# A change to a kernel

A Trainium2 kernel in raw Bass. Each change is traced through the code before it is run; then its result is given, and at the end why.

## The inputs

The reference program's inputs, by name, type and shape:

~~~text
x: float32 [8, 32, 512, 512]
L0_conv_finsler_params: float32 [32, 6]
L1_conv_w_ck: float32 [1, 32]
L1_conv_b_ck: float32 [1]
L1_conv_w_cq: float32 [32, 32]
L1_conv_b_cq: float32 [32]
L1_conv_w_sk: float32 [32, 32]
L1_conv_b_sk: float32 [32]
L1_conv_w_sq: float32 [32, 32]
L1_conv_b_sq: float32 [32]
L1_conv_w_f: float32 [32, 64]
L1_conv_b_f: float32 [32]
~~~

## The kernel

This version passes the check below. Parts that the changes do not touch are left out, as marked.

~~~python
from contextlib import ExitStack
import numpy as np
import concourse.bass as bass
from concourse import mybir
ALU = mybir.AluOpType
ACT = mybir.ActivationFunctionType
F32 = mybir.dt.float32
BF16 = mybir.dt.bfloat16
I32 = mybir.dt.int32
AX_X = mybir.AxisListType.X
RMAX = bass.bass_isa.ReduceOp.max
B, C, H, W = 8, 32, 512, 512
HW = H * W
P = 128
PAIRS = B // 2
R = 5
KS = 2 * R + 1
TAPS = KS * KS - 1
QUARTERS = 4
BANDS = P // (2 * QUARTERS)
TR, TC = H // BANDS, W // QUARTERS
HR, HC = TR + 2 * R, TC + 2 * R
BLK = TR * TC
XLEN = HR * HC + 12
CENTRE = R * HC + R
GC = 16
EPS = 1e-5
NEG = -1e30
ALPHA = 0.65
# ... lines 30 to 38 stand in the diff
OFFS = 24.0
KCAP = 16.5
AT = 4096
# ... lines 42 to 45 left out
BW = 32
MT = AT // BW
QB = TAPS // QUARTERS
CONSTS = 2 + 5 * 4 + 2 * 4 + 3 * 4 + 2
_W = dict(ident=P, same=P, qfold=P, bd=P, img=2, fold=32, sel=8 * P, iota=TAPS, radial=TAPS, offq=QB)
# ... lines 51 to 55 left out
def shape_constants():
# ... lines 57 to 75 left out
    off = (yy + R) * HC + xx + R
# ... lines 77 to 82 left out
def build(nc, x, fp, w_ck, b_ck, w_cq, b_cq, w_sk, b_sk, w_sq, b_sq, w_f, b_f, cst_d, basis_d, tie_d, out):
    x1_d = nc.dram_tensor("x1_scratch", [B, C, H, W], F32, kind="Internal").ap()
    ktab_d = nc.dram_tensor("ktab_scratch", [C, 2 * TAPS], F32, kind="Internal").ap()
    otab_d = nc.dram_tensor("otab_scratch", [C, TAPS], I32, kind="Internal").ap()
    with ExitStack() as ctx:
        def sb(name, shape, dt=F32):
            return ctx.enter_context(nc.sbuf_tensor(name, shape, dt))
        def sem(name):
            return ctx.enter_context(nc.semaphore(name))
        xt = [sb(f"xt{s}", [P, XLEN]) for s in range(2)]
        accf = sb("acc_first", [P, BLK])
        acc = [sb(f"acc{s}", [P, BLK]) for s in range(2)]
        junk = sb("junk", [P, HR // 2 * HC], BF16)
        pst = sb("stat_tile", [P, BLK])
# ... lines 97 to 114 left out
        pacc = sb("pacc", [P, 2, 3])
# ... lines 116 to 118 left out
        px = [sb(f"px{i}", [P, C]) for i in range(2)]
        p1 = [sb(f"p1{i}", [P, C]) for i in range(2)]
        csum = sb("csum", [P, C, 2])
        atab = sb("atab", [P, 8, 8])
        tb = sb("tb", [P, 4, C])
        tb4 = sb("tb4", [P, 4, QUARTERS, C])
        cols = sb("cols", [P, 4, 2])
        st = sb("st", [P, 8, C])
        wf = sb("weights", [P, 9, P])
        wsq, wcq, wf1, wf2, wck, wckp, ipw, wtmp = (wf[:, i, :] for i in range(8))
        wv, wa, wb = (sb(n, [P, P]) for n in ("wv", "wa", "wb"))
        bcol = sb("bcol", [P, 5])
        ones = sb("ones", [P, P])
# ... lines 132 to 144 left out
        pp = sb("pp", [32, BW])
        (W_SUM, W_NORM, W_INV, W_ALPHA, W_IALPHA, W_IDEN, WS_SUM, RM, BIASV, BIASZ, SKSUM, ASUM, ZC, KP, UC,
         REL, GATE, RG, R5, BIASO, TMP, WCOL, WRC, C_EK) = range(24)
        def cc(i):
            return col[:, i:i + 1]
        def const(name):
            return cst[:, CO[name][0]:CO[name][1]]
        ident = const("ident")
        sel = const("sel").rearrange("p (k m) -> p k m", k=8)
        ps_mix = ctx.enter_context(nc.psum_tensor("ps_mix", [P, CH], F32))
        ps_y = ctx.enter_context(nc.psum_tensor("ps_y", [P, CH], F32))
        ps_g = ctx.enter_context(nc.psum_tensor("ps_g", [P, CH], F32))
        ps_col = ctx.enter_context(nc.psum_tensor("ps_col", [P, 512], F32))
        ps_t = ctx.enter_context(nc.psum_tensor("ps_t", [P, 512], F32))
        small = ps_t[:, P:512]
# ... lines 160 to 170 left out
        tap_done = sem("tap_done")
        junk_w = sem("junk_w")
        sums_in = sem("sums_in")
# ... lines 174 to 177 left out
        mix_out = sem("mix_out")
        xs_step = sem("xs_step")
        csum_ready = sem("csum_ready")
# ... lines 181 to 186 stand in the diff
        at_in = [sem(f"at_in{s}") for s in range(2)]
        at_free = [sem(f"at_free{s}") for s in range(2)]
        z_ready = sem("z_ready")
# ... lines 190 to 196 left out
        wj_set = sem("wj_set")
        out_st = [sem(f"out_st{s}") for s in range(2)]
        to_pe = sem("to_pe")
        to_act = sem("to_act")
        to_pool = sem("to_pool")
        pe_small = sem("pe_small")
        act_small = sem("act_small")
        dve_small = sem("dve_small")
# ... lines 205 to 212 stand in the diff
            eng.wait_ge(semaphore, value)
            eng.sem_inc(passed, 1)
        def schedule():
            for g in range(PAIRS + 1):
                for blk in range(4):
                    yield g, blk
        def halo_loads(eng, g, c, s):
            X = xt[s][:, 0:HR * HC].rearrange("p (r c) -> p r c", c=HC)
            img = x.rearrange("b c h w -> c b h w")
            for q in range(QUARTERS):
# ... lines 223 to 226 left out
                src = img[bass.ds(c, 1), 2 * g:2 * g + 2, :, :]
                p0 = 32 * q
                eng.dma_start(X[p0:p0 + 2, R:HR, lo:hi],
                              src[0, :, 0:TR + R, col0:col0 + n]).then_inc(x_in[s], 16)
                for m in range(2):
                    base = src[0, m, TR - R:TR - R + HR, col0:col0 + n]
                    mid = bass.AP(base.tensor, base.offset, [[TR * W, BANDS - 2], [W, HR], [1, n]])
# ... lines 234 to 243 stand in the diff
            base = a[b].rearrange("c h w -> c (h w)")[:, bass.ds(t * AT, AT)]
            return bass.AP(base.tensor, base.offset, [[HW // QUARTERS, QUARTERS], [HW, C], [1, AT]])
        @block.sync
        def _(sp):
            for s in from_one:
                sp.sem_inc(s, 1)
            sp.dma_start(cst[:, :], cst_d).then_inc(const_in, 16)
            sp.dma_start(basis[:, :], basis_d).then_inc(const_in, 16)
            for i, (w, lo) in enumerate(((w_sq, 0), (w_cq, 0), (w_f, 0), (w_f, 32), (w_sk, 0))):
                for q in range(QUARTERS):
                    sp.dma_start(wraw[:, i, 32 * q:32 * q + 32], w[:, lo:lo + 32]).then_inc(const_in, 16)
            with nc.allow_non_contiguous_dma("a few hundred elements, once"):
                for q in range(QUARTERS):
                    sp.dma_start(wckr[:, 32 * q:32 * q + 32], w_ck).then_inc(const_in, 16)
                    sp.dma_start(fpt[:, 32 * q:32 * q + 32], fp.rearrange("c k -> k c")).then_inc(const_in, 16)
                for i, b in enumerate((b_sq, b_cq, b_f)):
                    for q in range(4):
                        sp.dma_start(bcol[32 * q:32 * q + 32, i:i + 1],
                                     b.rearrange("(c a) -> c a", a=1)).then_inc(const_in, 16)
                sp.dma_start(bcol[:, 3:4], bass.AP(b_ck.tensor, b_ck.offset, [[0, P], [1, 1]])).then_inc(const_in, 16)
                sp.dma_start(bcol[0:32, 4:5], b_sk.rearrange("(c a) -> c a", a=1)).then_inc(const_in, 16)
            sp.dma_start(accf[:, 0:QB * TAPS], tie_d).then_inc(tie_in, 16)
# ... lines 266 to 278 stand in the diff
                img, phase = divmod(blk, 2)
                if g > 0 and blk == 0:
                    for s in range(2):
                        sp.wait_ge(x1_st[s], STORES * (C // 2) * g + 1)
                def attention_loads(i, u, g=g, blk=blk, img=img, phase=phase):
                    k = 2 * i + u
                    ls = ((g - 1) * 4 + blk) * 8 + k
                    stored = ((g - 1) * 2 + img) * 8 + (k if phase == 1 else 0)
                    for s in range(2):
                        sp.wait_ge(at_free[s], ls + 1)
                        sp.wait_ge(out_st[s], 16 * stored + 1)
                        sp.dma_start(at[s][:, :], tile_of(x1_d, 2 * (g - 1) + img, 2 * k + s)).then_inc(at_in[s], 16)
                def body(i, u, g=g, blk=blk):
                    if g == PAIRS:
                        attention_loads(i, u)
                        return
                    i2 = 4 * blk + i
                    c = 2 * i2 + u
                    sp.wait_ge(x_free[u], g * (C // 2) + i2 + 1)
                    krs = bass.AP(ktab_d.tensor, 0, [[2 * TAPS, C], [1, 2 * TAPS]])[bass.ds(c, 1), :]
                    sp.dma_start(krow[:, u, :], bass.AP(krs.tensor, krs.offset, [[0, P], [1, 2 * TAPS]])
                                 ).then_inc(row_in[u], 16)
                    sp.dma_start(orow[:, u, :], otab_d[bass.ds(c, 1), :]).then_inc(row_in[u], 16)
                    halo_loads(sp, g, c, u)
# ... lines 303 to 309 stand in the diff
            pool.memset(ones[:, :], 1.0).then_inc(filled, 1)
            pool.memset(xt[0][:, :], NEG).then_inc(filled, 1)
            pool.memset(xt[1][:, :], NEG).then_inc(filled, 1)
            pool.memset(cc(C_EK), -2.0 * OFFS).then_inc(filled, 1)
            to_pool_n = 0
            for g, blk in schedule():
                img, phase = divmod(blk, 2)
# ... lines 317 to 328 stand in the diff
                    if g < PAIRS:
                        own_wait(pool, cur_free[u], g * (C // 2) + i2 + 1)
                        pool.tensor_copy(cur[:, u, :], stat[:, bass.ds(c, 1), :].rearrange("p a k -> p (a k)")
# ... lines 332 to 337 stand in the diff
                        b = 2 * (g - 1) + img
                        if phase == 1:
                            kb = ((g - 1) * 2 + img) * 8 + k
                            own_wait(pool, g_ready, 8 * kb + 1)
                            pool.tensor_copy(selk[:, u, :], sel[:, bass.ds(k, 1), :].rearrange("p a m -> p (a m)")
                                             ).then_inc(selk_set, 1)
                    if g < PAIRS:
                        own_wait(pool, sums_in, n + 1 + 1)
                        pool.tensor_tensor(bnd[:, 0:2], ex[:, u, 0:4:2], ex[:, u, 1:4:2], ALU.add).then_inc(bnd_step, 1)
                        own_wait(pool, bnd_step, 4 * n + 1)
                        pool.tensor_scalar(bnd[:, 2:4], bnd[:, 0:2], 1e-37, 1.01, ALU.add, ALU.mult
                                           ).then_inc(bnd_step, 2)
                        own_wait(pool, bnd_step, 4 * n + 3)
                        pool.tensor_tensor(bnd[:, 0:1], bnd[:, 2:3], bnd[:, 3:4], ALU.mult).then_inc(bnd_step, 1)
                        own_wait(pool, counted, n + 1)
                        pool.partition_all_reduce(cntm[:, :], cntp[:, u:u + 1], P, RMAX).then_inc(cnt_step, 1)
                        own_wait(pool, cnt_step, 2 * n + 1)
                        pool.tensor_copy(cnt[:, u:u + 1], cntm[0:1, :]).then_inc(cnt_step, 1)
                    if g > 0 and phase == 0:
                        ka = ((g - 1) * 2 + img) * 8 + k
# ... lines 358 to 364 stand in the diff
            for s in range(2):
# ... lines 366 to 371 stand in the diff
                act_in += 1
                act.wait_ge(to_act, act_in)
                A(out_, in_, fn, **kw).then_inc(act_small, 1)
            act.wait_ge(pe_small, 1)
            A(kk[:, :], small[:, 0:TAPS], ACT.Exp, scale=-E_EXP).then_inc(act_small, 1)
            act.wait_ge(filled, 4)
            act_in += 1
            act.wait_ge(to_act, act_in)
# ... lines 380 to 417 stand in the diff
                    k = 2 * i + u
                    ls = ((g - 1) * 4 + blk) * 8 + k
                    def exp_sum(j, src, scale, bias, col_):
                        act.wait_ge(junk_w, 6 * n + j + 1)
                        ins = A(junk[:, 0:src.shape[1]], src, ACT.Exp, scale=cur[:, u, scale:scale + 1],
                                bias=cur[:, u, bias:bias + 1], accum_out=ex[:, u, col_:col_ + 1])
                        ins.then_inc(junk_w, 1)
                        return ins
                    def y_evac(e):
                        s = e // NCH
                        act.wait_ge(y_ready, 8 * ls + e + 1)
                        if phase == 0:
                            A(ps_y[:, :], ps_y[:, :], ACT.Square, bias=cc(BIASV),
                              accum_out=yacc[:, u, e:e + 1]).then_inc(y_out, 1)
                        else:
                            A(at[s][:, e % NCH * CH:(e % NCH + 1) * CH], ps_y[:, :], ACT.Identity,
                              bias=cc(BIASO)).then_inc(y_out, 1)
                    if g < PAIRS:
                        act.wait_ge(cur_set, n + 1)
                        act.wait_ge(x_in[u], LOADS * (g * (C // 2) + i2 + 1))
# ... lines 438 to 443 stand in the diff
                        act.wait_ge(y_out, 8 * ls + NCH + 1)
# ... lines 445 to 456 stand in the diff
                        act.wait_ge(y_out, 8 * ls + 2 * NCH + 1)
                        act.sem_inc(at_free[1], 1)
                        act.dma_start(tile_of(out, 2 * (g - 1) + img, 2 * k + 1), at[1][:, :]
                                      ).then_inc(out_st[1], 16)
                    if g > 0 and phase == 0:
                        ka = ((g - 1) * 2 + img) * 8 + k
                        act.wait_ge(a_kept, ka + 1)
                        for s in range(2):
                            act.wait_ge(z_ready, 2 * ka + s + 1)
                            A(gates[:, bass.ds((2 * k + s) * MT, MT)], ps_t[:, 0:MT], ACT.Tanh, scale=0.5,
                              bias=cc(BIASZ)).then_inc(z_out, 1)
                            for e in range(NCH * s, NCH * s + NCH):
                                y_evac(e)
# ... lines 470 to 476 stand in the diff
                            A(acc[u][:, e * CH:(e + 1) * CH], ps_mix[:, :], ACT.Identity, bias=cur[:, u, 2:3],
                              accum_out=xacc[:, u, e:e + 1]).then_inc(mix_out, 1)
                        act.wait_ge(mix_out, 4 * n + 4 + 1)
                        act.sem_inc(cur_free[u], 1)
                        dst = x1_d.rearrange("b c h w -> c b h w")[bass.ds(c, 1), 2 * g:2 * g + 2, :, :]
                        for q in range(QUARTERS):
                            for m in range(2):
                                act.dma_start(dst[0, m, :, q * TC:(q + 1) * TC].rearrange("(b r) c -> b r c", r=TR),
                                              acc[u][32 * q + m:32 * q + 32:2, :].rearrange("p (r c) -> p r c", c=TC)
                                              ).then_inc(x1_st[u], 16)
                        A(xacc[:, u, 0:4], xacc[:, u, 0:4],
                          ACT.Identity, scale=-1.0 / BLK, accum_out=xacc[:, u, 5:6]).then_inc(xs_step, 1)
                        act.wait_ge(xs_step, 4 * n + 1 + 1)
                        for j in range(2):
                            act.wait_ge(junk_w, 6 * n + 4 + j + 1)
                            A(junk[:, 0:BLK // 2], acc[u][:, j * BLK // 2:(j + 1) * BLK // 2], ACT.Square,
                              bias=xacc[:, u, 5:6], accum_out=xacc[:, u, j:j + 1]).then_inc(junk_w, 1)
                        act.wait_ge(junk_w, 6 * n + 6 + 1)
                        A(xacc[:, u, 0:2], xacc[:, u, 0:2], ACT.Identity, accum_out=xacc[:, u, 7:8]
                          ).then_inc(xs_step, 1)
                        own_wait(act, xs_step, 4 * n + 2 + 1)
                        for f in range(2):
                            A(p1[f][:, bass.ds(c, 1)], xacc[:, u, 5 + 2 * f:6 + 2 * f], ACT.Identity
                              ).then_inc(xs_step, 1)
                        own_wait(act, csum_ready, n + 1 + 1)
# ... lines 502 to 508 stand in the diff
        def _(pe):
            M = nc.tensor.matmul
# ... lines 511 to 513 left out
            def wait_operands():
                nonlocal ins
                ins += 1
                pe.wait_ge(to_pe, ins)
# ... lines 518 to 521 left out
            M(small[:, 0:TAPS], fpt[:, :], basis[:, :], start=True, stop=True).then_inc(pe_small, 1)
            wait_operands()
            M(small[0:32, 0:2 * TAPS], const("fold"), sums[:, :], start=True, stop=True).then_inc(pe_small, 1)
            for i in range(4):
                wait_operands()
                M(small[:, 0:P], wraw[:, i, :], rep(ident[0:32, 0:32]), start=True, stop=True
                  ).then_inc(pe_small, 1)
            wait_operands()
            M(small[:, 0:P], wckr[:, :], ones[0:1, :], start=True, stop=True).then_inc(pe_small, 1)
            wait_operands()
            M(small[:, 0:1], wck, ones[:, 0:1], start=True, stop=True)
            M(small[:, 1:2], wck, cc(WCOL), start=True, stop=True)
            M(small[0:32, 2:3], wraw[:, 4, 0:32], ones[0:32, 0:1], start=True, stop=True).then_inc(pe_small, 1)
            def stats():
                for _ in range(2):
                    wait_operands()
# ... lines 538 to 576 stand in the diff
                            pe.wait_ge(z_out, 2 * ka + s + 1)
                            pe.wait_ge(at_in[s], 16 * (ls + 1))
                            runs = at[s][:, :].rearrange("p (m j) -> p j m", j=BW)
                            for j in range(BW):
                                last = M(ps_t[:, 0:MT], wj[:, j, :], runs[:, j, :], start=(j == 0), stop=(j == BW - 1))
                            last.then_inc(z_ready, 1)
                            for e in range(NCH * s, NCH * s + NCH):
                                pe.wait_ge(y_out, 8 * ls + e + 1)
                                for h in range(2):
                                    lo = e % NCH * CH + 512 * h
                                    last = M(ps_y[:, 512 * h:512 * h + 512], wv[:, :], at[s][:, lo:lo + 512],
                                             start=True, stop=True)
                                last.then_inc(y_ready, 1)
                    if g > 0 and phase == 1:
                        kb = ((g - 1) * 2 + img) * 8 + k
                        def spread(e):
                            q = e // 2
                            pe.wait_ge(gx_ready, 8 * kb + e + 1)
                            for h in range(2):
                                lo = e % 2 * CH + 512 * h
                                last = M(ps_g[:, 512 * h:512 * h + 512], selk[32 * q:32 * q + 32, u, :],
                                         gates[32 * q:32 * q + 32, lo:lo + 512], start=True, stop=True)
                            last.then_inc(g_ready, 1)
                        pe.wait_ge(selk_set, kb + 1)
                        spread(0)
                        for e in range(2 * NCH):
# ... lines 603 to 608 left out
                            for h in range(2):
# ... lines 610 to 612 left out
                                last = M(yh, wb[:, :], gx[:, e % 2, 512 * h:512 * h + 512], start=False, stop=True)
                            last.then_inc(y_ready, 1)
                    if g < PAIRS:
                        pe.wait_ge(diag_set, n + 1)
                        pe.wait_ge(tap_done, TAPS * (n + 1) + 1)
                        X = xt[u][:, 0:HR * HC].rearrange("p (r c) -> p r c", c=HC)
                        for e in range(NCH):
                            pe.wait_ge(mix_out, 4 * n + e + 1)
                            for h in range(2):
                                r0 = (e * CH + 512 * h) // TC
                                mh = ps_mix[:, 512 * h:512 * h + 512]
                                M(mh, ident, X[:, R + r0:R + r0 + 512 // TC, R:R + TC], start=True, stop=False)
                                last = M(mh, diag[:, u, :], acc[u][:, r0 * TC:r0 * TC + 512], start=False, stop=True)
                            last.then_inc(mix_ready, 1)
                        pe.wait_ge(mix_ready, 4 * n + 4)
                        pe.sem_inc(x_free[u], 1)
                        pe.wait_ge(csum_out, n + 1)
                        pe.wait_ge(mix_out, 4 * n + 4 + 1)
                        for r in range(TR):
# ... lines 632 to 638 stand in the diff
            links = 0
            pe_n = 0
            act_n = 0
            def link(i):
                nonlocal links
# ... lines 644 to 646 left out
            def from_pe():
                nonlocal pe_n
                pe_n += 1
                dve.wait_ge(pe_small, pe_n)
# ... lines 651 to 695 left out
            dve.sem_inc(to_act, 1)
# ... lines 697 to 711 left out
            dve.sem_inc(to_act, 1)
# ... lines 713 to 723 left out
            def stats(nmean, sq):
                ts(st[:, 0, :], nmean[:, :], -float(BLK), None, ALU.mult)
                dve.sem_inc(to_pe, 1)
                from_pe()
                link(V.tensor_copy(st[:, 2, :], small[:, 0:C]))
                def grouped(out_, in_, scale, bias):
                    pair = in_.rearrange("p (g a) -> p g a", a=2)
                    tt(st[:, 5, 0:GC], pair[:, :, 0], pair[:, :, 1], ALU.add)
                    ts(out_.rearrange("p (g a) -> p g a", a=2), st[:, 5, 0:GC].unsqueeze(2).to_broadcast([P, GC, 2]),
                       scale, bias, ALU.mult, ALU.add)
                grouped(st[:, 1, :], st[:, 2, :], 0.5 / HW, 0.0)
                stt(st[:, 3, :], nmean[:, :], 1.0, st[:, 1, :], ALU.mult, ALU.add)
                stt(st[:, 4, :], st[:, 3, :], float(BLK), st[:, 3, :], ALU.mult, ALU.mult)
                tt(st[:, 0, :], st[:, 4, :], sq[:, :], ALU.add)
                dve.sem_inc(to_pe, 1)
                from_pe()
                link(V.tensor_copy(st[:, 7, :], small[:, 0:C]))
                grouped(st[:, 4, :], st[:, 7, :], 0.5 / HW, EPS)
                dve.sem_inc(to_act, 1)
                from_act()
                link(V.reciprocal(st[:, 6, :], st[:, 5, :]))
                tt(st[:, 6, :], st[:, 6, :], st[:, 4, :], ALU.mult)
                tt(st[:, 3, :], st[:, 6, :], st[:, 5, :], ALU.add)
                ts(st[:, 3, :], st[:, 3, :], 0.5, None, ALU.mult)
                link(V.reciprocal(st[:, 6, :], st[:, 3, :]))
            def prepare_pair():
# ... lines 750 to 759 left out
                dve.sem_inc(to_act, 1)
            def prepare_attention():
                stats(p1[0], p1[1])
                link(V.tensor_copy(tb[:, 0, :], st[:, 1, :]))
                link(V.tensor_copy(tb[:, 1, :], st[:, 6, :]))
                stt(st[:, 4, :], st[:, 1, :], -float(HW), st[:, 2, :], ALU.mult, ALU.add)
                tt(tb[:, 3, :], st[:, 4, :], st[:, 6, :], ALU.mult)
                tt(st[:, 4, :], st[:, 7, :], st[:, 6, :], ALU.mult)
                tt(tb[:, 2, :], st[:, 4, :], st[:, 6, :], ALU.mult)
                for q in range(QUARTERS):
                    link(V.tensor_copy(tb4[:, :, q, :], tb[:, :, :]))
                dve.sem_inc(to_pe, 1)
                from_pe()
                link(V.tensor_copy(cols[:, :, :].rearrange("p a b -> p (a b)"), small[:, 0:8]))
                link(V.tensor_copy(classes[:, :, :].rearrange("p a b -> p (a b)"), small[0:32, 32:96]))
            def prepare_gates(img):
                m, r = cols[:, 0, img:img + 1], cols[:, 1, img:img + 1]
                ts(wv[:, :], ipw, r, None, ALU.mult)
                tt(cc(RM), r, m, ALU.mult)
                dve.sem_inc(to_pe, 1)
                from_pe()
                ts(cc(BIASV), small[:, 0:1], -1.0, None, ALU.mult)
                tt(cc(BIASZ), bcol[:, 0:1], small[:, 1:2], ALU.subtract)
                ts(cc(TMP), m, float(HW // BW), None, ALU.mult)
                tt(cc(WRC)[0:32], cc(WS_SUM)[0:32], r[0:32], ALU.mult)
                ts(pp[:, :], classes[:, img, :], cc(TMP)[0:32], cc(WRC)[0:32], ALU.subtract, ALU.mult)
                ts(cc(TMP)[0:32], bcol[0:32, 4:5], float(HW // BW), None, ALU.mult)
                ts(pp[:, :], pp[:, :], cc(TMP)[0:32], None, ALU.add)
                dve.sem_inc(to_pe, 1)
                from_pe()
                ts(skb[:, :], small[:, 0:BW], 1.0 / HW, None, ALU.mult)
                link(V.tensor_reduce(cc(SKSUM), skb[:, :], AX_X, ALU.add))
                ts(skr[:, :], skb[:, :], r, None, ALU.mult)
                dve.sem_inc(to_pool, 1)
                ts(cc(BIASZ), cc(BIASZ), cc(SKSUM), 0.5, ALU.mult, ALU.mult)
                dve.sem_inc(to_act, 1)
            def prepare_output(g, img):
                m, r = cols[:, 0, img:img + 1], cols[:, 1, img:img + 1]
                b2, sh = cols[:, 2, img:img + 1], cols[:, 3, img:img + 1]
                dve.wait_ge(a_kept, 8 * (2 * (g - 1) + img + 1) + 1)
                dve.wait_ge(y_out, 8 * (8 * (4 * (g - 1) + 2 * img + 1)) + 1)
                link(V.tensor_reduce(cc(ASUM), atab[:, :, :].rearrange("p a b -> p (a b)"), AX_X, ALU.add))
                dve.sem_inc(to_pe, 1)
                from_pe()
                tt(cc(ZC), small[:, 0:1], b2, ALU.subtract)
                ts(cc(ZC), cc(ZC), 0.5, None, ALU.mult)
                dve.sem_inc(to_pe, 1)
                from_pe()
                tt(cc(KP), small[:, 0:1], cc(W_IDEN), ALU.mult)
                stt(cc(UC), cc(KP), -0.5, cc(ZC), ALU.mult, ALU.add)
                tt(cc(UC), cc(UC), cc(W_IALPHA), ALU.mult)
                stt(cc(UC), sh, bcol[:, 3:4], cc(UC), ALU.mult, ALU.add)
                dve.sem_inc(to_pe, 1)
                from_pe()
                stt(cc(TMP), bcol[:, 3:4], float(HW), small[:, 1:2], ALU.mult, ALU.add)
                tt(cc(TMP), cc(TMP), bcol[:, 1:2], ALU.mult)
                tt(cc(REL), small[:, 0:1], cc(TMP), ALU.add)
                dve.sem_inc(to_act, 1)
                from_act()
                ts(cc(GATE), cc(GATE), -0.5, 0.5, ALU.mult, ALU.add)
                tt(cc(RG), cc(GATE), r, ALU.mult)
                ts(cc(R5), r, 0.5, None, ALU.mult)
                ts(wtmp, wf2, cc(R5), None, ALU.mult)
                stt(wa[:, :], wf1, cc(RG), wtmp, ALU.mult, ALU.add)
                tt(wa[:, :], wa[:, :], ident, ALU.add)
                ts(wb[:, :], wtmp, -1.0, None, ALU.mult)
                dve.sem_inc(to_pe, 1)
                from_pe()
                tt(cc(TMP), bcol[:, 2:3], m, ALU.add)
                tt(cc(BIASO), cc(TMP), small[:, 0:1], ALU.subtract)
# ... lines 830 to 847 stand in the diff
                    ls = ((g - 1) * 4 + blk) * 8 + k
                    kb = ((g - 1) * 2 + img) * 8 + k
                    def gate_chunk(e):
# ... lines 851 to 853 left out
                            dve.wait_ge(y_ready, 8 * ls + e - 1)
                        dve.wait_ge(g_ready, 8 * kb + e + 1 + 1)
                        V.scalar_tensor_tensor(gx[:, e % 2, :], at[e // NCH][:, e % NCH * CH:(e % NCH + 1) * CH],
# ... lines 857 to 862 stand in the diff
                        return
                    def shifted(off):
                        return xt[u][:, bass.ds(off, TR * HC)].rearrange("p (r c) -> p r c", c=HC)[:, :, 0:TC]
                    def block_of(a):
                        return a[:, :].rearrange("p (r c) -> p r c", c=TC)
                    def offsets(t0, count):
                        return nc.values_load_multi_w_load_instructions(
                            orow[0:1, u, bass.ds(t0, count)], engines=[mybir.EngineType.DVE], min_val=0,
                            max_val=2 * R * HC + 2 * R,
                            skip_runtime_bounds_check_because="a permutation of the table of offsets")[1]
                    dve.wait_ge(row_in[u], 32 * (g * (C // 2) + i2 + 1))
# ... lines 874 to 893 stand in the diff
                            dve.wait_ge(bnd_step, 4 * n + 4)
                            V.tensor_scalar(flag[:, :], krow[:, u, TAPS:2 * TAPS], bnd[:, 0:1], 0.0, ALU.is_lt, ALU.add,
                                            accum_out=cntp[:, u:u + 1]).then_inc(counted, 1)
                    own_wait(dve, cnt_step, 2 * n + 2)
                    need = dve.value_load(cnt[0:1, u:u + 1], min_val=0, max_val=TAPS)
                    def tap_groups(lo, hi):
                        with dve.Fori(lo, hi) as grp:
                            t0 = FIXED + grp * GRP
                            with dve.If(t0 < need):
                                off = offsets(t0, GRP)
                                for j in range(GRP):
                                    def tap(j=j):
                                        dve.wait_ge(tap_done, TAPS * n + t0 + j + 1)
                                        V.scalar_tensor_tensor(
                                            block_of(acc[u]), shifted(off[j]), pen[:, u, bass.ds(t0 + j, 1)],
                                            block_of(acc[u]), ALU.subtract, ALU.max).then_inc(tap_done, 1)
# ... lines 910 to 914 left out
                                    with dve.Else():
                                        dve.sem_inc(tap_done, 1)
                            with dve.Else():
                                dve.sem_inc(tap_done, GRP)
                    tap_groups(0, NEAR)
                    with dve.If(FIXED + NEAR * GRP < need):
# ... lines 921 to 927 stand in the diff
    import concourse.bacc as _bacc
    from concourse.bass_utils import run_bass_kernel_spmd as _run
# ... lines 930 to 935 left out
    args.append(nc.dram_tensor("out_0", (B, C, H, W), F32, kind="ExternalOutput").ap())
# ... lines 937 to 939 left out
~~~

## The check

Each version is built for the chip and then run in the instruction-level simulator with its race detector on. The run must end, and the outputs must be finite and agree with the reference within bounds. A version can fail by a data race, a semaphore race, a deadlock, NaN or inf, wrong values, a read of memory that it has not written, or a refusal by the build. The simulator fills memory that was never written with NaN and refuses most reads of bytes that still belong to an earlier tile.

## Change 1, to the kernel above

~~~diff
--- before.py
+++ after.py
@@ -30,9 +30,9 @@
 E_EXP = 2.0 * ALPHA / (2.0 * ALPHA - 1.0)
 NU = (2.0 * ALPHA - 1.0) * (2.0 * ALPHA) ** (-E_EXP)
 FIRST = 8
-FIXED = 12
+FIXED = 16
 COUNT_AT = 9
-GRP = 9
+GRP = 8
 NEAR = 5
 GROUPS = (TAPS - FIXED) // GRP
 BETA = 8.0
@@ -181,6 +181,9 @@
         csum_out = sem("csum_out")
         acc_free = [sem(f"acc_free{s}") for s in range(2)]
         x1_st = [sem(f"x1_st{s}") for s in range(2)]
+        pre = (pst, acc[0])
+        pre_in = [sem(f"pre_in{s}") for s in range(2)]
+        pre_free = [sem(f"pre_free{s}") for s in range(2)]
         pst_in = sem("pst_in")
         pst_free = sem("pst_free")
         ps_step = sem("ps_step")
@@ -205,8 +208,11 @@
         passed = sem("passed")
         tabs_small = sem("tabs_small")
         block = ctx.enter_context(nc.Block())
-        def loop(eng, count, body):
-            with eng.Fori(0, count // 2) as i:
+        def loop(eng, count, body, hook=None):
+            if hook is not None:
+                body(0, 0, hook)
+                body(0, 1)
+            with eng.Fori(0 if hook is None else 1, count // 2) as i:
                 for u in range(2):
                     body(i, u)
         def own_wait(eng, semaphore, value):
@@ -234,10 +240,10 @@
                     eng.dma_start(X[p0 + 2 + m:p0 + 30:2, :, lo:hi], mid).then_inc(x_in[s], 16)
                 eng.dma_start(X[p0 + 30:p0 + 32, 0:TR + R, lo:hi],
                               src[0, :, H - TR - R:H, col0:col0 + n]).then_inc(x_in[s], 16)
-        def stat_load(eng, g, c):
+        def stat_load(eng, g, c, dst, landed):
             base = x.rearrange("b c h w -> c b (h w)")[bass.ds(c, 1), 2 * g:2 * g + 2, 0:BLK]
             src = bass.AP(base.tensor, base.offset, [[BLK, HW // BLK], [C * HW, 2], [1, BLK]])
-            eng.dma_start(pst[:, :], src).then_inc(pst_in, 16)
+            eng.dma_start(dst[:, :], src).then_inc(landed, 16)
         from_one = (tap_done, sums_in, csum_out, csum_ready, xs_step, junk_w, mix_out, y_out, z_out, gx_ready, a_kept,
                     g_ready, x1_st[0], x1_st[1], out_st[0], out_st[1])
         def tile_of(a, b, t):
@@ -266,13 +272,10 @@
             sp.wait_ge(tabs_small, 2)
             sp.dma_start(ktab_d, krow_o[:, :]).then_inc(tabs_out, 16)
             sp.dma_start(otab_d, orow_o[:, :]).then_inc(tabs_out, 16)
-            def stat_step(g):
-                def body(i2, u):
-                    n = g * C + 2 * i2 + u
-                    sp.wait_ge(pst_free, n + 1)
-                    stat_load(sp, g, 2 * i2 + u)
-                return body
-            loop(sp, C, stat_step(0))
+            def first_stat(i, u):
+                sp.wait_ge(pre_free[u], i + 1)
+                stat_load(sp, 0, 2 * i + u, pre[u], pre_in[u])
+            loop(sp, C, first_stat)
             sp.wait_ge(tabs_out, 32)
             sp.wait_ge(filled, 4)
             for g, blk in schedule():
@@ -303,7 +306,8 @@
                     if g > 0:
                         attention_loads(i, u)
                     if g + 1 < PAIRS:
-                        stat_step(g + 1)(i2, u)
+                        sp.wait_ge(pst_free, g * C + 2 * i2 + u + 1)
+                        stat_load(sp, g + 1, 2 * i2 + u, pst, pst_in)
                 loop(sp, 8, body)
         @block.gpsimd
         def _(pool):
@@ -317,12 +321,13 @@
                 if blk == 0 and g < PAIRS:
                     to_pool_n += 1
                     pool.wait_ge(to_pool, to_pool_n)
-                if g > 0 and phase == 0:
+                def keys():
+                    nonlocal to_pool_n
                     to_pool_n += 1
                     pool.wait_ge(to_pool, to_pool_n)
                     pool.tensor_tensor(wj[:, :, :], wsq.unsqueeze(1).to_broadcast([P, BW, P]),
                                        skr[:, :].unsqueeze(2).to_broadcast([P, BW, P]), ALU.mult).then_inc(wj_set, 1)
-                def body(i, u, g=g, blk=blk, img=img, phase=phase):
+                def body(i, u, hook=None, g=g, blk=blk, img=img, phase=phase):
                     i2 = 4 * blk + i
                     n = g * C + 2 * i2 + u
                     c = 2 * i2 + u
@@ -332,6 +337,8 @@
                                          ).then_inc(cur_set, 1)
                         own_wait(pool, cur_set, n + 1)
                         pool.tensor_scalar(diag[:, u, :], ident, cur[:, u, 1:2], None, ALU.mult).then_inc(diag_set, 1)
+                    if hook:
+                        hook()
                     if g > 0:
                         k = 2 * i + u
                         ls = ((g - 1) * 4 + blk) * 8 + k
@@ -358,7 +365,7 @@
                         own_wait(pool, y_out, 8 * ls + 8 + 1)
                         pool.tensor_copy(atab[:, bass.ds(k, 1), :].rearrange("p a k -> p (a k)"), yacc[:, u, :]
                                          ).then_inc(a_kept, 1)
-                loop(pool, 8, body)
+                loop(pool, 8, body, keys if g > 0 and phase == 0 else None)
         @block.scalar
         def _(act):
             A = nc.scalar.activation
@@ -366,6 +373,8 @@
                 act.sem_inc(cur_free[s], 1)
                 act.sem_inc(acc_free[s], 1)
             act.sem_inc(pst_free, 1)
+            for s in range(2):
+                act.sem_inc(pre_free[s], 1)
             act_in = 0
             def small_fn(out_, in_, fn, **kw):
                 nonlocal act_in
@@ -380,38 +389,34 @@
             A(krow_o[:, TAPS:2 * TAPS], krow_o[:, TAPS:2 * TAPS], ACT.Exp, scale=BETA,
               bias=col[0:32, C_EK:C_EK + 1]).then_inc(tabs_small, 1)
             small_fn(cc(W_NORM), cc(W_NORM), ACT.Sqrt)
-            def stat_tile(g):
-                def body(i2, u):
-                    n = g * C + 2 * i2 + u
-                    act.wait_ge(pst_in, 16 * n + 16)
-                    A(pst[:, :], pst[:, :], ACT.Identity, scale=-1.0 / BLK, accum_out=pacc[:, u, 1:2]
-                      ).then_inc(ps_step, 1)
-                    act.wait_ge(ps_step, 3 * n + 1)
-                    A(pst[:, :], pst[:, :], ACT.Square, scale=-float(BLK), bias=pacc[:, u, 1:2],
-                      accum_out=pacc[:, u, 2:3]).then_inc(ps_step, 1)
-                    own_wait(act, ps_step, 3 * n + 2)
-                    act.sem_inc(pst_free, 1)
-                    for f in range(2):
-                        last = A(px[f][:, bass.ds(2 * i2 + u, 1)], pacc[:, u, f + 1:f + 2], ACT.Identity)
-                    last.then_inc(ps_step, 1)
-                return body
-            loop(act, C, stat_tile(0))
+            def stat_tile(n, c, u, buf, landed, loads, freed):
+                act.wait_ge(landed, 16 * loads)
+                A(buf[:, :], buf[:, :], ACT.Identity, scale=-1.0 / BLK, accum_out=pacc[:, u, 1:2]
+                  ).then_inc(ps_step, 1)
+                act.wait_ge(ps_step, 3 * n + 1)
+                A(buf[:, :], buf[:, :], ACT.Square, scale=-float(BLK), bias=pacc[:, u, 1:2],
+                  accum_out=pacc[:, u, 2:3]).then_inc(ps_step, 1)
+                own_wait(act, ps_step, 3 * n + 2)
+                act.sem_inc(freed, 1)
+                for f in range(2):
+                    last = A(px[f][:, bass.ds(c, 1)], pacc[:, u, f + 1:f + 2], ACT.Identity)
+                last.then_inc(ps_step, 1)
+            loop(act, C, lambda i, u: stat_tile(2 * i + u, 2 * i + u, u, pre[u], pre_in[u], i + 1, pre_free[u]))
             for g, blk in schedule():
                 img, phase = divmod(blk, 2)
-                if blk == 0 and g > 0:
-                    small_fn(st[:, 5, :], st[:, 4, :], ACT.Sqrt)
                 if blk == 0 and g < PAIRS:
                     small_fn(st[:, 5, :], st[:, 4, :], ACT.Sqrt)
                     act_in += 1
                     act.wait_ge(to_act, act_in)
-                if g > 0 and phase == 0:
+                def prepare(blk=blk, phase=phase):
+                    nonlocal act_in
+                    if blk == 0:
+                        small_fn(st[:, 5, :], st[:, 4, :], ACT.Sqrt)
+                    if phase == 1:
+                        small_fn(cc(GATE), cc(REL), ACT.Tanh, scale=0.5)
                     act_in += 1
                     act.wait_ge(to_act, act_in)
-                if g > 0 and phase == 1:
-                    small_fn(cc(GATE), cc(REL), ACT.Tanh, scale=0.5)
-                    act_in += 1
-                    act.wait_ge(to_act, act_in)
-                def body(i, u, g=g, blk=blk, img=img, phase=phase):
+                def body(i, u, hook=None, g=g, blk=blk, img=img, phase=phase):
                     i2 = 4 * blk + i
                     n = g * C + 2 * i2 + u
                     c = 2 * i2 + u
@@ -438,6 +443,14 @@
                         half = HR // 2 * HC
                         exp_sum(0, xt[u][:, 0:half], 3, 4, 0)
                         exp_sum(1, xt[u][:, half:2 * half], 3, 4, 1)
+                    if g < PAIRS:
+                        act.wait_ge(tap_done, TAPS * n + FIRST + 1)
+                        exp_sum(2, accf[:, 0:BLK // 2], 5, 6, 2)
+                        exp_sum(3, accf[:, BLK // 2:BLK], 5, 6, 3)
+                        act.wait_ge(junk_w, 6 * n + 4 + 1)
+                        act.sem_inc(sums_in, 1)
+                    if hook:
+                        hook()
                     if g > 0 and phase == 1:
                         for e in range(NCH):
                             y_evac(e)
@@ -445,12 +458,6 @@
                         act.sem_inc(at_free[0], 1)
                         act.dma_start(tile_of(out, 2 * (g - 1) + img, 2 * k + 0), at[0][:, :]
                                       ).then_inc(out_st[0], 16)
-                    if g < PAIRS:
-                        act.wait_ge(tap_done, TAPS * n + FIRST + 1)
-                        exp_sum(2, accf[:, 0:BLK // 2], 5, 6, 2)
-                        exp_sum(3, accf[:, BLK // 2:BLK], 5, 6, 3)
-                        act.wait_ge(junk_w, 6 * n + 4 + 1)
-                        act.sem_inc(sums_in, 1)
                     if g > 0 and phase == 1:
                         for e in range(NCH, 2 * NCH):
                             y_evac(e)
@@ -470,7 +477,7 @@
                             act.wait_ge(y_out, 8 * ls + 4 * s + 4 + 1)
                             act.sem_inc(at_free[s], 1)
                     if g < PAIRS - 1:
-                        stat_tile(g + 1)(i2, u)
+                        stat_tile(n + C, c, u, pst, pst_in, n + 1, pst_free)
                     if g < PAIRS:
                         for e in range(NCH):
                             act.wait_ge(mix_ready, 4 * n + e + 1)
@@ -502,7 +509,7 @@
                         A(csum[:, bass.ds(c, 1), :].rearrange("p a k -> p (a k)"), ps_col[:, 0:2], ACT.Identity
                           ).then_inc(csum_out, 1)
                         act.sem_inc(acc_free[u], 1)
-                loop(act, 8, body)
+                loop(act, 8, body, prepare if g > 0 else None)
             for s in range(2):
                 act.wait_ge(out_st[s], 16 * 8 * B + 1)
         @block.tensor
@@ -538,39 +545,42 @@
                     M(small[:, 0:C], const("same"), st[:, 0, :], start=True, stop=True).then_inc(pe_small, 1)
             for g, blk in schedule():
                 img, phase = divmod(blk, 2)
-                if blk == 0 and g > 0:
-                    stats()
-                    wait_operands()
-                    for f in range(4):
-                        last = M(small[:, 2 * f:2 * f + 2], tb4[:, f, :, :].rearrange("p q c -> p (q c)"), ident[:, 0:2], start=True, stop=True)
-                    for m in range(2):
-                        last = M(small[0:32, 32 * m + 32:32 * m + 64], csum[:, :, m], const("fold"), start=True, stop=True)
-                    last.then_inc(pe_small, 1)
                 if blk == 0 and g < PAIRS:
                     stats()
-                if g > 0 and phase == 0:
-                    wait_operands()
-                    M(small[:, 0:1], wv[:, :], cols[:, 0, img:img + 1], start=True, stop=True)
-                    M(small[:, 1:2], wsq, cc(RM), start=True, stop=True).then_inc(pe_small, 1)
-                    wait_operands()
-                    M(small[:, 0:BW], ones[0:32, :], pp[:, :], start=True, stop=True).then_inc(pe_small, 1)
-                    pe.wait_ge(wj_set, 2 * (g - 1) + img + 1)
-                if g > 0 and phase == 1:
-                    wait_operands()
-                    M(small[:, 0:1], const("qfold"), cc(ASUM), start=True, stop=True).then_inc(pe_small, 1)
-                    wait_operands()
-                    M(small[:, 0:1], wckp, cc(ZC), start=True, stop=True).then_inc(pe_small, 1)
-                    wait_operands()
-                    M(small[:, 0:1], wcq, cc(UC), start=True, stop=True)
-                    M(small[:, 1:2], wck, cols[:, 3, img:img + 1], start=True, stop=True).then_inc(pe_small, 1)
-                    wait_operands()
-                    M(small[:, 0:1], wa[:, :], cols[:, 0, img:img + 1], start=True, stop=True
-                      ).then_inc(pe_small, 1)
-                def body(i, u, g=g, blk=blk, img=img, phase=phase):
+                def prepare(blk=blk, img=img, phase=phase):
+                    if blk == 0:
+                        stats()
+                        wait_operands()
+                        for f in range(4):
+                            last = M(small[:, 2 * f:2 * f + 2], tb4[:, f, :, :].rearrange("p q c -> p (q c)"), ident[:, 0:2], start=True, stop=True)
+                        for m in range(2):
+                            last = M(small[0:32, 32 * m + 32:32 * m + 64], csum[:, :, m], const("fold"), start=True, stop=True)
+                        last.then_inc(pe_small, 1)
+                    if phase == 0:
+                        wait_operands()
+                        M(small[:, 0:1], wv[:, :], cols[:, 0, img:img + 1], start=True, stop=True)
+                        M(small[:, 1:2], wsq, cc(RM), start=True, stop=True).then_inc(pe_small, 1)
+                        wait_operands()
+                        M(small[:, 0:BW], ones[0:32, :], pp[:, :], start=True, stop=True).then_inc(pe_small, 1)
+                        pe.wait_ge(wj_set, 2 * (g - 1) + img + 1)
+                    if phase == 1:
+                        wait_operands()
+                        M(small[:, 0:1], const("qfold"), cc(ASUM), start=True, stop=True).then_inc(pe_small, 1)
+                        wait_operands()
+                        M(small[:, 0:1], wckp, cc(ZC), start=True, stop=True).then_inc(pe_small, 1)
+                        wait_operands()
+                        M(small[:, 0:1], wcq, cc(UC), start=True, stop=True)
+                        M(small[:, 1:2], wck, cols[:, 3, img:img + 1], start=True, stop=True).then_inc(pe_small, 1)
+                        wait_operands()
+                        M(small[:, 0:1], wa[:, :], cols[:, 0, img:img + 1], start=True, stop=True
+                          ).then_inc(pe_small, 1)
+                def body(i, u, hook=None, g=g, blk=blk, img=img, phase=phase):
                     i2 = 4 * blk + i
                     n = g * C + 2 * i2 + u
                     k = 2 * i + u
                     ls = ((g - 1) * 4 + blk) * 8 + k
+                    if hook:
+                        hook()
                     if g > 0 and phase == 0:
                         ka = ((g - 1) * 2 + img) * 8 + k
                         for s in range(2):
@@ -632,7 +642,7 @@
                             last = M(ps_col[:, 0:2], acc[u][:, r * TC:(r + 1) * TC], const("img"),
                                      start=(r == 0), stop=(r == TR - 1))
                         last.then_inc(csum_ready, 1)
-                loop(pe, 8, body)
+                loop(pe, 8, body, prepare if g > 0 else None)
         @block.vector
         def _(dve):
             V = nc.vector
@@ -830,18 +840,19 @@
                 dve.sem_inc(to_act, 1)
             for g, blk in schedule():
                 img, phase = divmod(blk, 2)
-                if blk == 0 and g > 0:
-                    dve.wait_ge(xs_step, 4 * g * C + 1)
-                    dve.wait_ge(csum_out, g * C + 1)
-                    prepare_attention()
                 if blk == 0 and g < PAIRS:
                     dve.wait_ge(ps_step, 3 * (g + 1) * C)
                     prepare_pair()
-                if g > 0 and phase == 0:
-                    prepare_gates(img)
-                if g > 0 and phase == 1:
-                    prepare_output(g, img)
-                def body(i, u, g=g, blk=blk, img=img, phase=phase):
+                def prepare(g=g, blk=blk, img=img, phase=phase):
+                    if blk == 0:
+                        dve.wait_ge(xs_step, 4 * g * C + 1)
+                        dve.wait_ge(csum_out, g * C + 1)
+                        prepare_attention()
+                    if phase == 0:
+                        prepare_gates(img)
+                    else:
+                        prepare_output(g, img)
+                def body(i, u, hook=None, g=g, blk=blk, img=img, phase=phase):
                     i2 = 4 * blk + i
                     n = g * C + 2 * i2 + u
                     k = 2 * i + u
@@ -857,6 +868,8 @@
                                                cols[:, 0, img:img + 1], ps_g[:, :], ALU.subtract, ALU.mult
                                                ).then_inc(gx_ready, 1)
                     if g == PAIRS:
+                        if hook:
+                            hook()
                         if phase == 1:
                             for e in range(2 * NCH):
                                 gate_chunk(e)
@@ -874,20 +887,23 @@
                     dve.wait_ge(cur_set, n + 1)
                     V.tensor_scalar(pen[:, u, :], krow[:, u, 0:TAPS], cur[:, u, 0:1], None, ALU.mult
                                     ).then_inc(pen_set, 1)
-                    off = offsets(0, FIXED)
+                    off = offsets(0, FIRST)
                     dve.wait_ge(x_in[u], LOADS * (g * (C // 2) + i2 + 1))
                     dve.wait_ge(sums_in, n + 1)
                     for t in range(FIXED):
                         if t == FIRST:
                             dve.wait_ge(x1_st[u], STORES * (g * (C // 2) + i2) + 1)
                             dve.wait_ge(acc_free[u], g * (C // 2) + i2 + 1)
-                        before = CENTRE if t == 0 else None
+                        if t == FIRST // 2:
+                            off += offsets(FIRST, FIXED - FIRST)
                         in1 = shifted(CENTRE) if t == 0 else block_of(accf if t <= FIRST else acc[u])
                         if t == 0:
                             dve.wait_ge(pen_set, n + 1)
                         dve.wait_ge(tap_done, TAPS * n + t + 1)
                         V.scalar_tensor_tensor(block_of(accf if t < FIRST else acc[u]), shifted(off[t]),
                                                pen[:, u, t:t + 1], in1, ALU.subtract, ALU.max).then_inc(tap_done, 1)
+                        if hook and t == FIRST - 1:
+                            hook()
                         if g > 0 and phase == 1 and t >= FIXED - 2 * NCH:
                             gate_chunk(t - (FIXED - 2 * NCH))
                         if t == COUNT_AT:
@@ -921,7 +937,7 @@
                         tap_groups(NEAR, GROUPS)
                     with dve.Else():
                         dve.sem_inc(tap_done, (GROUPS - NEAR) * GRP)
-                loop(dve, 8, body)
+                loop(dve, 8, body, prepare if g > 0 else None)
 _INS = ["x", "L0_conv_finsler_params", "L1_conv_w_ck", "L1_conv_b_ck", "L1_conv_w_cq", "L1_conv_b_cq", "L1_conv_w_sk",
         "L1_conv_b_sk", "L1_conv_w_sq", "L1_conv_b_sq", "L1_conv_w_f", "L1_conv_b_f"]
 def kernel(**inputs):
~~~

### Trace

1. Hunks in order.
   - Constants: `FIXED` 12→16, `GRP` 9→8.
   - Semaphores: new `pre = (pst, acc[0])`, `pre_in[2]`, `pre_free[2]`.
   - `loop` gains `hook`, peeling trip 0.
   - `stat_load` takes a destination and a semaphore.
   - SP: the first statistics pass alternates `pst` and `acc[0]`; the main loop's load for pair g+1 still goes to `pst` on `pst_free`/`pst_in`, with the count restarted at zero.
   - Pool: the `wj` product becomes hook `keys`, run after `diag`.
   - ACT: `pre_free` seeded; `stat_tile` parameterised; the attention small functions become hook `prepare`; exp sums 2 and 3 move before the phase-1 evacuation.
   - PE: the small attention matmuls on `ps_t` become a hook at the body's start.
   - DVE: attention preparation becomes a hook after tap 7; offsets load in two batches of 8.

2. Constants. `TAPS` = 11·11−1 = 120. Fixed taps run 0..15; `GROUPS` = 104/8 = 13, so groups start at 16, 24, ..., 112 and the last ends at 119. Near groups are 5 and far ones 8; `(GROUPS - NEAR) * GRP` = 64, and 16+40+64 = 120. `NCH` = 4096/1024 = 4, so gate chunks fall at t = 8..15, after the hook at t = 7. Counts agree.

3. Offsets. `offsets(0, FIRST)` gives 8 values; at t = 4 `off += offsets(8, 8)` extends the list before `off[8]` is used. `orow` is covered by the earlier `row_in` wait. This closes.

4. Peeled loop. With a hook, `body(0, 0, hook)`, `body(0, 1)`, then `Fori(1, 4)` covers i = 0..3. Without one, `Fori(0, 4)` does. SP has no hook and runs the same eight trips.

5. Does the hook deadlock? At g = 1, blk 0, `prepare_pair` now comes first on DVE, PE and ACT alike, ahead of the attention handshakes. DVE then issues taps 0..7, bringing `tap_done` to 120·32+9. ACT's `tap_done` wait of `TAPS * n + FIRST + 1` is that same value, so its exp sums run and ACT reaches its hook. PE's hook is first in its body. The Pool hook waits for `to_pool`, raised by DVE in `prepare_gates` after `prepare_pair`'s signal. DVE's waits `xs_step` 4·32+1 and `csum_out` 33 are met by the preceding pair's work. No cycle appears in the printed lines.

6. Does the hook overwrite something in use? `cols` is rewritten by DVE after its earlier gate chunks, and the `link` waits in `stats` come between. `prepare_output` still waits on `a_kept` and `y_out`. `small` and the z columns share the `ps_t` bank, but z matmuls of this block follow PE's hook in PE's stream. Nothing is found here.

7. First statistics pass, slot by slot. ACT seeds `pre_free[0]` and `pre_free[1]` with 1. SP at i waits `pre_free[u] >= i+1`; ACT waits `pre_in[u] >= 16*(i+1)`, and frees after `own_wait(act, ps_step, 3 * n + 2)`, which covers the Square. For i = 0, 1 and 15 the waits are 1, 2 and 16, each met by the tile before in the same slot. Within the pass both buffers are guarded.

8. Does `acc[0]` leave the pass safely? DVE first writes `acc[0]` at t = 8 of pair 0, after `dve.wait_ge(ps_step, 3 * (g + 1) * C)` = 96, meaning all 32 tiles have completed. ACT's own later use follows that. Closed by that wait.

9. Does `pst` leave the pass safely? Its last use in the pass is i = 15, u = 0, tile n = 30. SP issues that load after `pre_free[0] >= 16`, which means tile 28 is done. SP then waits `pre_free[1] >= 16`, meaning tile 29 is done, and issues the `acc[0]` load for tile 31. The `pass` ends there: SP never waits for `pre_free[0] >= 17` or for `pre_in[0] >= 256`.

10. What follows on SP: `sp.wait_ge(tabs_out, 32)` concerns the table stores, and `filled` concerns Pool memsets. At g = 0, blk 0, i = 0, u = 0 the body waits `x_free[0] >= 1`, loads `krow`, `orow` and the halo, and then reaches `sp.wait_ge(pst_free, g * C + 2 * i2 + u + 1)`, which is 1.

11. Who gives that 1? ACT's seed `act.sem_inc(pst_free, 1)`, executed at the head of its stream before the first statistics loop. In the old code every tile of the pass also raised `pst_free`, and SP at g = 1 asked for 33, so all 32 tiles were done. The new pass raises `pre_free` instead, so the value 1 stands from the beginning and the wait is passed at once.

12. Could the `x_free` wait order it instead? The printed increment is PE's `pe.sem_inc(x_free[u], 1)` after a mix; the first value of 1 must come from a seed in left-out lines. That seed's place is not printed. The old code needed no such link, and a seed held until ACT's tile 30 is shown nowhere. The halo DMAs add delay but no wait on ACT.

13. So the load for pair 1, channel 0 writes all of `pst` while tile 30 may still be landing there, or while ACT runs Identity and Square in place over it. Two `[128, 4096]` ACTIVATEs take about 7 µs by the ScalarE page's 0.833 ns per element, whereas SP issues some 18 DMAs before the new load. The Trainium skill's DMA page says that two DMAs through the same engine are not ordered in their writes; only a completion semaphore orders them. Neither DMA against DMA nor DMA against ACT is ordered here.

14. The main loop afterwards is sound: the load for n = 1 waits `pst_free >= 2`, raised after `stat_tile(n + C, ...)` on n = 0, and `16 * (n + 1)` matches. Only the hand-over from `pre` to `pst` is open.

15. Weighing: the hooks, counts and `acc[0]` close. The unguarded hand-over of `pst` does not, and it is met at the very start of the main loop, before any wrong statistic could reach an output. The forecast is a data race on `pst`; wrong values would be only its possible consequence.

Verdict before the run: it fails with a data race (chance of passing: 6 in 100).

### Result

The version failed with a data race.

~~~text
RaceCondition: Single-core race (core 0)
WRITE(stat_tile) without proper synchronization with prior op WRITE(stat_tile) that updates pre_in0 to 256, but this WRITE only waited on pre_in0 >= 240. Both are SDMA packets (numbered per (queue, engine) ring, over the whole run, in the order their producers registered them): prior is packets on HWDGE queue of SP (qSPDynamicHW) engines 0,1,2,3,4,5,6,7,8,9,10,11,12,13,14,15 (#77 on engine 0); current is packets on HWDGE queue of SP (qSPDynamicHW) engines 0,1,2,3,4,5,6,7,8,9,10,11,12,13,14,15 (#97 on engine 0): same ring (engine 0), but no packet from #77 up to (not including) #97 carries DMB  [cut]
Prior Instruction I-130 :  SP DMACopy out=[dt.float32@stat_tile_set:[[4096, 128], [1, 1], [1, 4096]], R64[SP_bcreg0_lo:SP_bcreg0_hi]] in=[dt.float32@in_x_set:R[SP_tmp_128][[4096, 64], [8388608, 2], [1, 4096]], R64[SP_bcreg0_lo:SP_bcreg0_hi]] queue=qSPDynamicHW mode=Copy oob_is_err=True cce_op=AluOpType.bypass single_packet=False ant_dge_precooked=False  update:S[pre_in0]+=16
Current Instruction I-250 :  SP DMACopy out=[dt.float32@stat_tile_set:[[4096, 128], [1, 1], [1, 4096]], R64[SP_bcreg0_lo:SP_bcreg0_hi]] in=[dt.float32@in_x_set:R[SP_tmp_248][[4096, 64], [8388608, 2], [1, 4096]], R64[SP_bcreg0_lo:SP_bcreg0_hi]] queue=qSPDynamicHW mode=Copy oob_is_err=True cce_op=AluOpType.bypass single_packet=False ant_dge_precooked=False  update:S[pst_in]+=16
~~~

## Trying a fix

Steps 9 to 11 found this fault: I-130 is tile 30's load (`pre_in0` 256); I-250 is the first `pst_in` load, ordered only behind tile 28 (240). ACT's early `pst_free` seed must follow the pass, delaying only the load that needs it. The message is cut after "DMB".

~~~diff
--- before.py
+++ after.py
@@ -373,5 +373,4 @@
                 act.sem_inc(cur_free[s], 1)
                 act.sem_inc(acc_free[s], 1)
-            act.sem_inc(pst_free, 1)
             for s in range(2):
                 act.sem_inc(pre_free[s], 1)
@@ -403,4 +402,5 @@
                 last.then_inc(ps_step, 1)
             loop(act, C, lambda i, u: stat_tile(2 * i + u, 2 * i + u, u, pre[u], pre_in[u], i + 1, pre_free[u]))
+            act.sem_inc(pst_free, 1)
             for g, blk in schedule():
                 img, phase = divmod(blk, 2)
~~~

ACT now raises `pst_free` to 1 only after waiting for `pre_in[0]` at 256 and for tile 30's Square, so SP's first `pst` load follows both. Later counts are unchanged. ACT's pass needs only loads SP has already issued, so no cycle arises. `acc[0]` remains covered by `ps_step` at 96. The remaining risk is a fault in the moved hooks that the early stop hid, since left-out lines limit that reading. Chance of passing: 85 in 100.

The patched version passed the check.

The run confirms the cure on this check; the patched version was not run on a chip. "ordered only behind tile 28" holds for `pst`; SP had also waited for tile 29 through `pre_free[1]`. "delaying only the load that needs it" is false: SP runs in order, so a held load holds those behind it. The seed also waits for tile 31 on `acc[0]`; `sp.wait_ge(pre_free[0], C // 2 + 1)` before that load would ask less, but that form was not run.

## Why change 1 failed

The rule is in the message and the Trainium skill's DMA page: writes of two DMAs on one ring are not ordered by the ring; the issuer must first know the earlier one complete, here by a wait of its own or through another engine's signal. A chip would be exposed too, since ACT may still be reading and rewriting `pst`; that was not run. Before the change one semaphore served both phases, so its running count covered the hand-over.

The trace in hindsight. Steps 9 to 11 decided it, and the patched version closes that gap.

Step 7 is false in "each met by the tile before in the same slot": for i = 0 the wait of 1 is met by ACT's seed `act.sem_inc(pre_free[s], 1)`; the waits of 2 and 16 follow a tile.

Step 11 is false in "SP at g = 1 asked for 33": the old body called `stat_step(g + 1)(i2, u)`, so SP asked for 33 at g = 0, the same point at which the changed code asks for 1.

Step 12 rested on left-out lines for the first `x_free` increment. The result settles it, since the waits before I-250 proved no more than 240 of `pre_in[0]`. Step 13's race of the load against ACT is not named by the message.

To carry over. When a buffer's first phase moves to new semaphores, recount what the old semaphore's seed still proves at the first wait of the next phase. Here a seed given before the phase let the next load in with nothing to prove that the buffer's last tile was finished.
